# A change to a kernel

A Trainium2 kernel in Tile. Each change is traced through the code before it is run; then its result is given, and at the end why.

## The inputs

From the reference program:

~~~python
kernel_name = 'mk_hybrid_d1_jaxref_r4_43a904'
~~~

The reference program's inputs, by name, type and shape:

~~~text
L0_attn_a_x: float32 [2, 1024, 512]
L0_attn_a_W_qkv: float32 [1536, 512]
L0_attn_a_b_qkv: float32 [1536]
L0_attn_a_W_out: float32 [512, 512]
L0_attn_a_b_out: float32 [512]
L0_attn_b_w_qkv: float32 [512, 1536]
L0_attn_b_b_qkv: float32 [1536]
L0_attn_b_w_proj: float32 [512, 512]
L0_attn_b_b_proj: float32 [512]
L0_ffn_w_gate: float32 [2048, 512]
L0_ffn_w_up: float32 [2048, 512]
L0_ffn_w_down: float32 [512, 2048]
~~~

## The kernel

This version passes the check below. Parts that the changes do not touch are left out, as marked.

~~~python
from contextlib import ExitStack, nullcontext
import concourse.bass as bass
import concourse.tile as tile
from concourse import bass_isa, mybir
from concourse.masks import make_identity
from concourse._compat import with_exitstack
FP = mybir.dt.float32
HP = mybir.dt.float16
BF = mybir.dt.bfloat16
I32 = mybir.dt.int32
AF = mybir.ActivationFunctionType
ALU = mybir.AluOpType
AX = mybir.AxisListType
PSUM = bass.MemoryType.PSUM
DRAM = bass.MemoryType.DRAM
NB, S, C = 2, 1024, 512
HID = 2048
TB = 512
RS = 32.0 ** -0.5
NEG = -float(2.0 ** 100)
QKV_AT = [(-2.6, 0.5), (0.5, 2.2), (2.2, 5.0), (7.0, 11.5), (12.6, 16.2), (16.8, 20.2), (20.8, 24.2), (24.8, 28.2)]
S_AT, T_AT = (-1.4, -0.6), (0.1, 1.0)
RINGS = (7, 3)
LOAD_AT = -1.98
PREP2_AT = (5.0, 11.5)
SUM_J = 1
BUFS = {"xn": 2, "x1": 6, "v": 4, "p": 2, "phl": 2, "so": 3, "tmp": 2, "hl": 2, "ot": 5, "wa": 2, "gu": 3, "wd": 3, "th": 2, "gh": 4}
PREP_AT = (-1.0, 3.8)
FFN_AT = [(4, 0.0), (8, 0.9), (12, 1.55), (16, 2.9), (20, 3.55), (24, 4.9), (28, 5.55), (32, 6.9), (36, 8.01)]
QUEUES = {"split": "sync", "stage": "sync", "w1": "sync", "x": "sync", "wq": "sync", "qkst": "sync", "vst": "sync", "qkld": "sync", "vld": "sync", "mt": "sync", "wo": "sync", "wg": "sync", "wd": "sync", "out": "sync", "c": "sync"}
MANUAL = {mybir.EngineType.PE}
HI = "ap"
P_LN, P_EVAC, P_ATT, P_ATD, P_FIN = 100, 300, 200, 0, 100
XS = 1024.0
PSC = 16384.0
@with_exitstack
def tile_two_layers(ctx, tc, x, w1, bp1, bv1, bo1, w2, bp2, bv2, bo2, wgu, wd, out):
    nc = tc.nc
    pool = lambda name, bufs, **k: ctx.enter_context(tc.tile_pool(name=name, bufs=bufs, **k))
    cst = pool("cst", 1)
    lay = pool("lay", 1)
    ring = pool("ring", 1)
    st = pool("st", 2)
    xnp = pool("xn", BUFS["xn"])
    x1p = pool("x1", BUFS["x1"])
    xtp = pool("xt", 1)
    stp = pool("stg", 1)
    vp = pool("v", BUFS["v"])
    pp = pool("p", BUFS["p"])
    phl = pool("phl", BUFS["phl"])
    sop = pool("so", 1)
    tmp = pool("tmp", BUFS["tmp"])
    hlp = pool("hl", BUFS["hl"])
    otp = pool("ot", BUFS["ot"])
    wap = pool("wa", BUFS["wa"])
    gup = pool("gu", BUFS["gu"])
    wdp = pool("wd", BUFS["wd"])
    thp = pool("th", BUFS["th"])
    ghp = pool("gh", BUFS["gh"])
    drs = pool("drs", 1, space=DRAM)
# ... lines 61 to 65 left out
    QUEUE = {k: getattr(nc, v) for k, v in QUEUES.items()}
    ident = cst.tile([128, 128], FP, tag="ident", name="ident")
    make_identity(nc, ident)
    identh = cst.tile([128, 128], HP, tag="identh", name="identh")
    nc.gpsimd.tensor_copy(identh, ident)
    maskS = cst.tile([128, 640], BF, tag="maskS", name="maskS")
# ... lines 72 to 74 left out
    sel = cst.tile([8, 4, 32], HP, tag="sel", name="sel")
    nc.vector.tensor_tensor(sel, ident[0:8, 0:4].unsqueeze(2).to_broadcast([8, 4, 32]),
                            ident[0:8, 4:8].unsqueeze(2).to_broadcast([8, 4, 32]), ALU.add)
    psc = cst.tile([2, TB], HP, tag="psc", name="psc")
    nc.gpsimd.memset(psc, PSC)
    mhalf = cst.tile([128, 1], FP, tag="mhalf", name="mhalf")
    nc.gpsimd.memset(mhalf, -0.5)
    half = cst.tile([128, 1], FP, tag="half", name="half")
    nc.gpsimd.memset(half, 0.5)
    NK, NQ = RINGS
    kst = [ring.tile([128, 4, TB], HP, tag=f"k{i}", name=f"k{i}") for i in range(NK)]
    qst = [ring.tile([128, 4, TB], HP, tag=f"q{i}", name=f"q{i}") for i in range(NQ)]
    ws1 = drs.tile([8, 128, 2, 2, 512], HP, tag="ws1", name="ws1")
    ws2 = drs.tile([8, 128, 2, 2, 512], HP, tag="ws2", name="ws2")
    wsg = drs.tile([16, 128, 2, 2, 512], HP, tag="wsg", name="wsg")
    wsd = drs.tile([8, 128, 2, 2, 512], HP, tag="wsd", name="wsd")
    xmid = drs.tile([NB * S, C], FP, tag="xmid", name="xmid")
    def pow2(f, inv, a):
        n = a.shape[-1]
        t = st.tile([128, 4], FP, tag="p2", name="p2", bufs=2)
        nc.vector.tensor_scalar(t[:, :n], a, 1e-30, None, ALU.max)
        nc.vector.tensor_scalar(f.bitcast(I32), t[:, :n].bitcast(I32), 0x7F800000, None, ALU.bitwise_and)
        nc.vector.reciprocal(inv, f)
    def split_chunk(src, dst, sc, into=gup, tag="gu", hi="pp"):
        o = into.tile([128, 2, 2, 512], HP, tag=tag, name="wsplit")
        for sub in range(2):
            if hi[sub] == "a":
                nc.scalar.activation(o[:, sub, 0, :], src[:, sub, :], AF.Copy, scale=sc[sub])
            else:
                nc.gpsimd.tensor_scalar(o[:, sub, 0, :], src[:, sub, :], sc[sub], 0.0, ALU.mult, ALU.add)
            nc.vector.scalar_tensor_tensor(o[:, sub, 1, :], src[:, sub, :], sc[sub], o[:, sub, 0, :],
                                           ALU.mult, ALU.subtract)
        QUEUE["split"].dma_start(dst, o)
        return o
    def stage(src, c):
        t = wdp.tile([128, 2, 512], FP, tag="wd", name="wstage")
        QUEUE["stage"].dma_start(t, src[:, c * 1024:(c + 1) * 1024].rearrange("p (s n) -> p s n", s=2))
        return t
    def amax(dst, src):
        nc.vector.tensor_reduce(dst, src, AX.X, ALU.max, apply_absolute_value=True)
    def ssq(dst, src):
        j = tmp.tile([128, 512], FP, tag="t", name="sqj")
        for sub in range(2):
            nc.scalar.activation(j, src[:, sub, :], AF.Square, accum_out=dst[:, sub:sub + 1])
    def allmax(pk, n):
        ar = st.tile([128, 4], FP, tag="ar", name="ar")
        nc.gpsimd.partition_all_reduce(ar[:, 0:n], pk[:, 0:n], 128, bass_isa.ReduceOp.max)
        return ar
    def root(a):
        nc.gpsimd.tensor_tensor(a, a, half, ALU.pow)
    def attn_scales(am, bpt, L):
        pk = st.tile([128, 4], FP, tag="pk", name="pk")
        nc.vector.tensor_reduce(pk[:, 0:1], am[:, 0:12], AX.X, ALU.max)
        amax(pk[:, 1:2], bpt)
        ar = allmax(pk, 2)
        root(ar[:, 0:1])
        nc.vector.scalar_tensor_tensor(ar[:, 1:2], ar[:, 0:1], 512.0, ar[:, 1:2], ALU.mult, ALU.add)
        f = lay.tile([128, 2], FP, tag=f"f{L}", name=f"f{L}")
        inv = lay.tile([128, 2], FP, tag=f"inv{L}", name=f"inv{L}")
        pow2(f, inv, ar[:, 0:2])
        sc = lay.tile([128, 12], FP, tag=f"sc{L}", name=f"sc{L}")
# ... lines 136 to 145 left out
        bt = lay.tile([128, 8], FP, tag=f"bt{L}", name=f"bt{L}")
# ... lines 147 to 155 left out
    def out_scales(am, r, L):
        pk = st.tile([128, 4], FP, tag="pk", name="pko")
        nc.vector.tensor_reduce(pk[:, 0:1], am, AX.X, ALU.max)
        ar = allmax(pk, 1)
        root(ar[:, 0:1])
        f = lay.tile([128, 2], FP, tag=f"fo{L}", name=f"fo{L}")
        pow2(f[:, 0:1], f[:, 1:2], ar[:, 0:1])
        nc.vector.tensor_scalar(r["swo"], f[:, 1:2], 2.0 ** 13, None, ALU.mult)
        nc.vector.tensor_scalar(r["co"], r["fb"], f[:, 0:1], 2.0 ** -24, ALU.mult, ALU.mult)
    def load_bp(L):
        t = lay.tile([128, 12], FP, tag=f"bp{L}", name=f"bp{L}")
        nc.sync.dma_start(t, bp2 if L else bp1)
        return t
    def load_bv(L):
        r = rr[L]
        r["bv"] = lay.tile([128, 512], FP, tag="bv", name=f"bv{L}")
        nc.sync.dma_start(r["bv"], (bv2 if L else bv1).to_broadcast([128, 512]))
        nc.vector.tensor_scalar(r["bv"], r["bv"], r["s"], None, ALU.mult)
    def load_bo(L):
        rr[L]["bo"] = lay.tile([128, 512], FP, tag="bo", name=f"bo{L}")
        nc.sync.dma_start(rr[L]["bo"], (bo2 if L else bo1).to_broadcast([128, 512]))
    def view(t):
        return t.rearrange("p s n -> p (s n)").rearrange("p (s n) -> p s n", s=2)
    def load_attn1():
        bpt = load_bp(0)
        hold = []
        for c in range(8):
            if c < 4:
                t = vp.tile([128, 2, 512], FP, tag="v", name="w1v")
            else:
                t = pp.tile([128, 2, 512], FP, tag="pf", name="w1p") if c < 6 else \
                    wdp.tile([128, 2, 512], FP, tag="wd", name="w1d")
            QUEUE["w1"].dma_start(t, w1[:, c * 1024:(c + 1) * 1024].rearrange("p (s n) -> p s n", s=2))
            hold.append(t)
        return hold, bpt
    def scale_attn1(hold, bpt):
        am = lay.tile([128, 16], FP, tag="am", name="am1")
        for c in range(6):
            ssq(am[:, 2 * c:2 * c + 2], hold[c])
        r = attn_scales(am[:, 0:12], bpt, 0)
        for c in range(6, 8):
            ssq(am[:, 2 * c:2 * c + 2], hold[c])
        out_scales(am[:, 12:16], r, 0)
        r["ws"] = ws1
        return r
    def prep_attn2_units():
        u = []
        am = lay.tile([128, 16], FP, tag="am", name="am2")
        for c in range(8):
            u.append(lambda c=c: ssq(am[:, 2 * c:2 * c + 2], stage(w2, c)))
        def scales():
            r = attn_scales(am[:, 0:12], load_bp(1), 1)
            out_scales(am[:, 12:16], r, 1)
            r["ws"] = ws2
            rr[1] = r
        def split(c):
            k = rr[1]["swo"] if c >= 6 else rr[1]["sw"]
            split_chunk(stage(w2, c), ws2[c], (k, k))
        u.append(scales)
        for c in range(8):
            u.append(lambda c=c: split(c))
        return u
    def prep_ffn_units(rf):
        u = []
        for q in range(4):
            z = {}
            am = lay.tile([128, 2, 4], FP, tag=f"amf{q % 2}", name=f"amf{q}")
            amd = lay.tile([128, 4], FP, tag=f"amd{q % 2}", name=f"amd{q}")
            sc = lay.tile([128, 5], FP, tag=f"scf{q}", name=f"scf{q}")
            fd = lay.tile([128, 2], FP, tag=f"fd{q}", name=f"fd{q}")
            rf[q] = {"ct": sc[:, 3:4], "cd": sc[:, 4:5]}
            def load(q=q, z=z):
                t = stp.tile([128, 2, 2, 512], FP, tag="stg", name="wst2")
                z["t"] = [t[:, 0], t[:, 1]]
                for c in range(4):
                    src = wgu[:, (4 * q + c) * 1024:(4 * q + c + 1) * 1024].rearrange("p (s n) -> p s n", s=2)
                    if c < 2:
                        QUEUE["stage"].dma_start(z["t"][c], src)
                    else:
                        z["t"].append(stage(wgu, 4 * q + c))
            u.append(load)
            for c in range(4):
                u.append(lambda c=c, am=am, z=z: amax(am[:, :, c], z["t"][c]))
            def scales(am=am, sc=sc, q=q):
                pk = st.tile([128, 4], FP, tag="pk", name="pkf")
                nc.vector.tensor_reduce(pk[:, 0:2], am, AX.X, ALU.max)
                ar = allmax(pk, 2)
                f = lay.tile([128, 2], FP, tag=f"ff{q % 2}", name="ff")
                inv = lay.tile([128, 2], FP, tag=f"invf{q % 2}", name="invf")
                pow2(f, inv, ar[:, 0:2])
                nc.vector.tensor_scalar(sc[:, 0:2], inv, 2.0 ** 13, None, ALU.mult)
                nc.vector.tensor_scalar(sc[:, 3:4], f[:, 0:1], 2.0 ** -24, None, ALU.mult)
                nc.vector.tensor_scalar(sc[:, 4:5], f[:, 0:1], f[:, 1:2], 2.0 ** -8, ALU.mult, ALU.mult)
            u.append(scales)
            for c in range(4):
                u.append(lambda c=c, z=z, sc=sc, q=q: split_chunk(z["t"][c], wsg[4 * q + c], (sc[:, 0:1], sc[:, 1:2]),
                                                                  hi=HI))
            def down1(z=z, amd=amd, q=q):
                z["d"] = [stage(wd, 2 * q + c) for c in range(2)]
                for c in range(2):
                    ssq(amd[:, 2 * c:2 * c + 2], z["d"][c])
            def down2(z=z, amd=amd, sc=sc, fd=fd):
                pk = st.tile([128, 4], FP, tag="pk", name="pkd")
                nc.vector.tensor_reduce(pk[:, 0:1], amd, AX.X, ALU.max)
                ar = allmax(pk, 1)
                root(ar[:, 0:1])
                pow2(fd[:, 0:1], fd[:, 1:2], ar[:, 0:1])
                nc.vector.tensor_scalar(sc[:, 2:3], fd[:, 1:2], 2.0 ** 13, None, ALU.mult)
                nc.vector.tensor_scalar(sc[:, 4:5], sc[:, 4:5], fd[:, 0:1], None, ALU.mult)
            u += [down1, down2]
            for c in range(2):
                u.append(lambda c=c, z=z, sc=sc, q=q: split_chunk(z["d"][c], wsd[2 * q + c], (sc[:, 2:3], sc[:, 2:3]),
                                                                  hi=HI))
        return u
    def ahead(offset):
        return tc.high_priority(offset) if offset else nullcontext()
    def three(ps, lhs, rhs, n):
        m = 3 * n
        i = 0
        for k in range(n):
            if k:
                yield
            for a, b in ((0, 0), (0, 1), (1, 0)):
                nc.tensor.matmul(ps, lhsT=lhs(k, a), rhs=rhs(k, b), start=(i == 0), stop=(i == m - 1))
                i += 1
    def steps_of(w, n, f):
        it = []
        def step():
            if not it:
                it.append(f())
            next(it[0], None)
        return [(w / n, step)] * n
    def norm(src):
        with ahead(P_LN):
            s6 = st.tile([128, 6], FP, tag="s6", name="s6", bufs=3)
            nc.vector.bn_stats(s6, src)
            mv = st.tile([128, 2], FP, tag="mv", name="mv", bufs=3)
            nc.vector.bn_aggr(mv, s6)
            a = st.tile([128, 2], FP, tag="lna", name="lna", bufs=3)
            nc.vector.tensor_scalar(a[:, 0:1], mv[:, 0:1], -1.0, None, ALU.mult)
            nc.vector.tensor_scalar(a[:, 1:2], mv[:, 1:2], 1e-5, None, ALU.add)
            rs = st.tile([128, 1], FP, tag="lnr", name="lnr", bufs=3)
            nc.gpsimd.tensor_tensor(rs, a[:, 1:2], mhalf, ALU.pow)
            xn = xnp.tile([128, 512], FP, tag="xn", name="xn")
            nc.gpsimd.tensor_scalar(xn, src, a[:, 0:1], rs, ALU.add, ALU.mult)
        return xn
    def turn(xn, xT, tt):
        with ahead(P_LN):
            ps = psS.tile([128, 4, 128], FP, tag="s", name="psx")
            for k in range(4):
                nc.tensor.transpose(ps[:, k, :], xn[:, k * 128:(k + 1) * 128], ident)
            cols = slice(tt * 128, (tt + 1) * 128)
            nc.scalar.activation(xT[:, :, 0, cols], ps, AF.Copy, scale=XS)
            nc.vector.scalar_tensor_tensor(xT[:, :, 1, cols], ps, XS, xT[:, :, 0, cols], ALU.mult, ALU.subtract)
    steps = [(L, b, k) for L in range(2) for b in range(NB) for k in range(2)]
    K, Q, V, O, QD, VD = {}, {}, {}, {}, {}, {}
    def row0(n):
        L, b, k = steps[n]
        return b * S + k * TB
    def load_x(n, tt, into, tag):
        src = x if steps[n][0] == 0 else xmid
        xt = into.tile([128, 512], FP, tag=tag, name="xin")
        QUEUE["x"].dma_start(xt, src[row0(n) + tt * 128: row0(n) + (tt + 1) * 128, :])
        return xt
    def split(dst, t):
        nc.gpsimd.tensor_scalar(dst[:, 0, :], t, 1.0, 0.0, ALU.mult, ALU.add)
        nc.gpsimd.tensor_tensor(dst[:, 1, :], t, dst[:, 0, :], ALU.subtract)
    def qkv(n, given=None):
        u = []
        z = {}
        def ln(tt):
            z["xn", tt] = norm(given["x"][tt] if given else load_x(n, tt, xnp, "xin"))
        def lnt(tt):
            if tt == 0:
                z["xT"] = xtp.tile([128, 4, 2, TB], HP, tag="xtq", name=f"xtq{n}")
            turn(z["xn", tt], z["xT"], tt)
        def weights(c):
            if given:
                return given["w"](c)
            t = wap.tile([128, 2, 2, 512], HP, tag="wa", name="wqkv")
            QUEUE["wq"].dma_start(t, rr[steps[n][0]]["ws"][c])
            return t
        def qk(g, which):
            r = rr[steps[n][0]]
            if which == 0:
                z["w", g] = weights(g)
            xT, w = z["xT"], z["w", g]
            ps = psD.tile([128, 512], FP, tag="d", name="psqk")
            yield from three(ps, lambda k, a: w[:, which, a, k * 128:(k + 1) * 128],
                  lambda k, a: xT[:, k, a, :], 4)
            t = tmp.tile([128, 512], FP, tag="t", name="qkt")
            with ahead(P_EVAC):
                nc.scalar.activation(t, ps, AF.Identity, scale=r["cq" if which == 0 else "ck"],
                                     bias=r["bias"][:, 2 * g + which:2 * g + which + 1])
            hl = hlp.tile([128, 2, 512], HP, tag="hl", name="hl")
            split(hl, t)
            d = drr.tile([4, 2, 32, 512], HP, tag="qd", name="qd")
            QUEUE["qkst"].dma_start(d[:, 0, :, :], hl[:, 0, :])
            QUEUE["qkst"].dma_start(d[:, 1, :, :], hl[:, 1, :])
            QD[n, g, which] = d
        def v(tt):
            r = rr[steps[n][0]]
            if tt == 0:
                if steps[n][1:] == (0, 0):
                    load_bv(steps[n][0])
                z["wv"] = [weights(4), weights(5)]
                VD[n] = drr.tile([128, 4, 2, 512], HP, tag="vd", name="vd", bufs=4)
            xT, wv = z["xT"], z["wv"]
            ps = psD.tile([128, 512], FP, tag="d", name="psv")
            yield from three(ps, lambda k, a: xT[:, k, a, tt * 128:(tt + 1) * 128],
                  lambda k, a: wv[k // 2][:, k % 2, a, :], 4)
            t = tmp.tile([128, 512], FP, tag="t", name="vt")
            with ahead(P_EVAC):
                nc.vector.scalar_tensor_tensor(t, ps, r["ck"], r["bv"], ALU.mult, ALU.add)
            hl = hlp.tile([128, 2, 512], HP, tag="hl", name="hlv")
            split(hl, t)
            QUEUE["vst"].dma_start(VD[n][:, tt], hl)
        a = [(0.25, lambda tt=tt: ln(tt)) for tt in range(4)]
        b = [(0.25, lambda tt=tt: lnt(tt)) for tt in range(4)]
        u += [a[0], a[1], b[0], a[2], b[1], a[3], b[2], b[3]]
        for g in range(4):
            for w in range(2):
                u += steps_of(1, 4, lambda g=g, w=w: qk(g, w))
            if g == 1:
                for tt in range(4):
                    u += steps_of(1, 4, lambda tt=tt: v(tt))
        return u
    def load_qk(n, g):
        for which in range(2):
            d = QD.pop((n, g, which))
            both = d.rearrange("h r d n -> (r d) h n")
            hi = d[:, 0, :, :].rearrange("h d n -> d h n")
            if which == 0:
                q = qst[(4 * n + g) % NQ]
                Q[n, g] = q
                QUEUE["qkld"].dma_start(q[0:64, :, :], both)
                QUEUE["qkld"].dma_start(q[64:96, :, :], hi)
            else:
                kk = kst[(4 * n + g) % NK]
                K[n, g] = kk
                QUEUE["qkld"].dma_start(kk[0:32, :, :], hi)
                QUEUE["qkld"].dma_start(kk[32:96, :, :], both)
    def load_v(n, i):
        if i == 0:
            V[n] = []
        t = vp.tile([128, 4, 2, 256], HP, tag="v", name=f"v{n}_{i}")
        QUEUE["vld"].dma_start(t, VD[n][:, :, :, i * 256:(i + 1) * 256])
        V[n].append(t)
    ST = {}
    def s_unit(n, g, i, p):
        L, b, blk = steps[n]
        r, nk = rr[L], blk + 1
        if (n, g) not in ST:
            ST[n, g] = [st.tile([128, 4, 4, 2], FP, tag="bst", name="bst"),
                        st.tile([128, 4, 4, 2], FP, tag="sst", name="sst")]
        bst, sst = ST[n, g]
        q = Q[n, g]
        kk = K[n - nk + 1 + p, g]
        diag = p == nk - 1
        w = (i + 1) * 128 if diag else 512
        msk = maskS[:, 640 - w:640] if diag else maskS[:, 0:512]
        for h in range(4):
            if h:
                yield
            ps = psS.tile([128, 512], FP, tag="s", name="pss")
            with ahead(P_ATT):
                nc.tensor.matmul(ps[:, :w], lhsT=q[0:96, h, i * 128:(i + 1) * 128],
                                 rhs=kk[0:96, h, 0:w], start=True, stop=True)
            so = sop.tile([128, 512], FP, tag="so", name="so", bufs=BUFS["so"])
            bb = bst[:, i, h, p:p + 1]
            with ahead(P_ATD):
                nc.vector.tensor_tensor_reduce(out=so[:, :w], in0=ps[:, :w], in1=msk, op0=ALU.add,
                                               op1=ALU.min, scale=r["nal"], scalar=3.0e38, accum_out=bb)
                nc.scalar.activation(so[:, :w], so[:, :w], AF.Exp, scale=-1.0, bias=bb,
                                     accum_out=sst[:, i, h, p:p + 1])
    def s_fin(n, g):
        L, b, blk = steps[n]
        r, nk = rr[L], blk + 1
        bst, sst = ST[n, g]
        q = Q[n, g]
        m = st.tile([128, 4, 2, 4], HP, tag="mr", name="mr")
        m1, m2 = m[:, :, 0, :], m[:, :, 1, :]
        with ahead(P_FIN):
            if nk == 2:
                bm = st.tile([128, 4, 4], FP, tag="bm", name="bm")
                nc.vector.tensor_tensor(bm, bst[:, :, :, 0], bst[:, :, :, 1], ALU.min)
            else:
                bm = bst[:, :, :, 0]
            nc.vector.tensor_scalar(m1, bm, r["cm"], None, ALU.mult)
            nc.vector.scalar_tensor_tensor(m2, bm, r["cm"], m1, ALU.mult, ALU.subtract)
        yield
        with ahead(P_FIN):
            mt = rows(m, "mt")
            for t in range(2):
                QUEUE["mt"].dma_start(q[96 + t:97 + t, :, :], mt[4 * t:4 * t + 4, :])
        ST[n, g] = (bst, sst, m1, m2)
    def rows(m, tag):
        pm = psT.tile([8, 4, 128], HP, tag="s", name="pm")
        for i in range(4):
            nc.tensor.transpose(pm[:, i, :], m[:, i].rearrange("p t h -> p (t h)"), identh)
        mt = st.tile([8, TB], HP, tag=tag, name="mt", bufs=2 if tag == "mt" else 1)
        nc.scalar.copy(mt, pm.rearrange("p a b -> p (a b)"))
        return mt
    def s_sum(n, g):
# ... lines 460 to 462 left out
        bh = st.tile([128, 4, 4], FP, tag="bh", name="bh")
        nc.vector.tensor_tensor(bh, m1, m2, ALU.add)
        dl = st.tile([128, nk, 4, 4], FP, tag=f"dl{nk}", name="dl")
# ... lines 466 to 468 left out
        sm = st.tile([128, 4, 4], FP, tag="sm", name="sm")
# ... lines 470 to 474 left out
        ri = st.tile([128, 4, 2, 4], HP, tag="ri", name="ri")
# ... lines 476 to 480 left out
        prb = psT.tile([128, 512], FP, tag="s", name="prb")
        nc.tensor.matmul(prb, lhsT=sel.rearrange("p a b -> p (a b)"), rhs=rt, start=True, stop=True)
        rb = tmp.tile([128, 512], FP, tag="rb", name="rb", bufs=1)
        nc.scalar.activation(rb, prb, AF.Copy, scale=2.0 ** -28)
        ST[n, g] = rb
    PA, PH, LAST = {}, {}, {}
    def geo(n, j):
        dj = j - 4 * steps[n][2]
        q0 = dj * 128 if dj > 0 else 0
        return dj, q0, 512 - q0
    def t_unit(n, g, j):
# ... lines 492 to 496 left out
        hl = phl.tile([128, 2, 4, 512], HP, tag="phl", name="phl")
        PH[n, g, j] = hl
        for hp in range(2):
            pf = pp.tile([128, 2, 512], FP, tag="pf", name="pf")
            for h2 in range(2):
# ... lines 502 to 504 left out
                pt = psT.tile([128, 512], FP, tag="s", name="pst")
# ... lines 506 to 517 left out
    def av_unit(n, g, j):
        blk = steps[n][2]
        nj = 4 * (blk + 1)
        if j == 0:
            PA[n, g] = psA.tile([128, 512], FP, tag="a", name="pa")
        pa = PA[n, g]
        dj, q0, w = geo(n, j)
        hl = PH.pop((n, g, j))
# ... lines 526 to 535 left out
    def av_end(n, g):
        of = tmp.tile([128, 512], FP, tag="t", name="of")
        nc.vector.tensor_tensor(of, PA.pop((n, g)), ST.pop((n, g)), ALU.mult)
        o = otp.tile([128, 2, 512], HP, tag="o", name=f"o{n}_{g}")
        nc.gpsimd.tensor_scalar(o[:, 0, :], of, 1.0, 0.0, ALU.mult, ALU.add)
        LAST[n] = nc.gpsimd.tensor_tensor(o[:, 1, :], of, o[:, 0, :], ALU.subtract)
        O[n, g] = o
    def s_stream(k):
        n, g = k // 4, k % 4
        nk = steps[n][2] + 1
        u = []
        for i in range(4):
            for p in range(nk):
                u += steps_of(4, 4, lambda i=i, p=p: s_unit(n, g, i, p))
        return u + steps_of(2, 2, lambda: s_fin(n, g))
    def t_stream(k):
        n, g = k // 4, k % 4
        nj = 4 * (steps[n][2] + 1)
        u = []
        extra = steps_of(1, 3, lambda: s_sum(n, g))
        for j in range(nj + 1):
            t = steps_of(4, 4, lambda j=j: t_unit(n, g, j)) if j < nj else []
            v = steps_of(2, 3, lambda j=j: av_unit(n, g, j - 1)) if j else []
            u += t + v
            if extra and j >= SUM_J:
                u += [extra.pop(0)] if j < nj - 1 else extra
                if j >= nj - 1:
                    extra = []
        u.append((0.1, lambda: av_end(n, g)))
        return u
    def ffn(n, rf):
        L, b, k = steps[n]
        src = x if L == 0 else xmid
        dst = out if L == 1 else xmid
        z = {"x1": [], "wo": [], "gh": [], "wd": []}
        u = []
        def proj(tt):
# ... lines 573 to 575 left out
            if tt == 0:
                z["xT"] = xtp.tile([128, 4, 2, TB], HP, tag="xtf", name=f"xtf{n}")
                for i in range(2):
                    t = gup.tile([128, 2, 2, 512], HP, tag="gu", name="wo")
                    QUEUE["wo"].dma_start(t, r["ws"][6 + i])
                    z["wo"].append(t)
            wo = z["wo"]
            xr = x1p.tile([128, 512], FP, tag="x1", name="x1")
            QUEUE["x"].dma_start(xr, src[row0(n) + tt * 128: row0(n) + (tt + 1) * 128, :])
            with tc.issue_after(LAST[n].ins):
                nc.gpsimd.tensor_tensor(xr, xr, r["bo"], ALU.add)
            ps = psD.tile([128, 512], FP, tag="d", name="pso")
            yield from three(ps, lambda k, a: O[n, k][:, a, tt * 128:(tt + 1) * 128],
                  lambda k, a: wo[k // 2][:, k % 2, a, :], 4)
            with ahead(P_EVAC):
                nc.vector.scalar_tensor_tensor(xr, ps, r["co"], xr, ALU.mult, ALU.add)
            z["x1"].append(xr)
            z["xn", tt] = norm(xr)
        def gate_up(qt, c):
            xT = z["xT"]
            w = gup.tile([128, 2, 2, 512], HP, tag="gu", name="wgut")
            QUEUE["wg"].dma_start(w, wsg[4 * qt + c])
            pg = psD.tile([128, 512], FP, tag="d", name="pg")
            yield from three(pg, lambda k, a: w[:, 0, a, k * 128:(k + 1) * 128], lambda k, a: xT[:, k, a, :], 4)
            th = thp.tile([128, 512], FP, tag="th", name="th")
            with ahead(P_EVAC):
                nc.scalar.activation(th, pg, AF.Tanh, scale=rf[qt]["ct"])
                nc.vector.scalar_tensor_tensor(th, th, 1.0, pg, ALU.add, ALU.mult)
            yield
            pu = psD.tile([128, 512], FP, tag="d", name="pu")
            yield from three(pu, lambda k, a: w[:, 1, a, k * 128:(k + 1) * 128], lambda k, a: xT[:, k, a, :], 4)
            with ahead(P_EVAC):
                nc.vector.scalar_tensor_tensor(th, th, 2.0 ** -52, pu, ALU.mult, ALU.mult)
            hl = ghp.tile([128, 2, 512], HP, tag="gh", name="gh")
            nc.gpsimd.tensor_scalar(hl[:, 0, :], th, 1.0, 0.0, ALU.mult, ALU.add)
            nc.vector.tensor_tensor(hl[:, 1, :], th, hl[:, 0, :], ALU.subtract)
            z["gh"].append(hl)
        def down(qt, tt):
            if tt == 0:
                z["wds"] = []
                for i in range(2):
                    t = wdp.tile([128, 2, 2, 512], HP, tag="wd", name="wdt")
                    QUEUE["wd"].dma_start(t, wsd[2 * qt + i])
                    z["wds"].append(t)
            gh, wds, x1 = z["gh"][4 * qt:4 * qt + 4], z["wds"], z["x1"][tt]
            ps = psD.tile([128, 512], FP, tag="d", name="psd")
            yield from three(ps, lambda k, a: gh[k][:, a, tt * 128:(tt + 1) * 128],
                  lambda k, a: wds[k // 2][:, k % 2, a, :], 4)
            with ahead(P_EVAC):
                nc.vector.scalar_tensor_tensor(x1, ps, rf[qt]["cd"], x1, ALU.mult, ALU.add)
            if qt == 3:
                QUEUE["out"].dma_start(dst[row0(n) + tt * 128: row0(n) + (tt + 1) * 128, :], x1)
        for tt in range(4):
            u.append(steps_of(1, 4, lambda tt=tt: proj(tt)))
        for tt in range(4):
            u.append([(0.25, lambda tt=tt: turn(z["xn", tt], z["xT"], tt))])
        for qt in range(4):
            for c in range(4):
                u.append(steps_of(2, 8, lambda qt=qt, c=c: gate_up(qt, c)))
            for tt in range(4):
                u.append(steps_of(1, 4, lambda qt=qt, tt=tt: down(qt, tt)))
        return u
    xs0 = [load_x(0, tt, x1p, "x1") for tt in range(4)]
    hold, bpt1 = load_attn1()
    for kk in kst:
        QUEUE["c"].dma_start(kk[96:98, :, :], psc.unsqueeze(1).to_broadcast([2, 4, TB]))
    rr = [None, None]
    N = len(steps)
    NS = 4 * N
    rf = {}
    def split1(c):
        k = rr[0]["swo"] if c >= 6 else rr[0]["sw"]
        return split_chunk(hold[c], ws1[c], (k, k), wap, "wa", hi="aa")
    line = []
    def put(lo, hi, u, rank):
        tot = sum(w for w, _ in u)
        a = 0
        for w, f in u:
            line.append((lo + (hi - lo) * (a + 0.5 * w) / tot, rank, len(line), f))
            a += w
    def one(u):
        return [(1, f) for f in u]
    def scale1():
        rr[0] = scale_attn1(hold, bpt1)
    for n in range(N):
        u = qkv(n, {"x": xs0, "w": split1} if n == 0 else None)
        lo, hi = QKV_AT[n]
        if n == 0:
            put(-3.0, -2.9, u[:8], 0)
            put(-2.8, -2.7, one([scale1]), 0)
            u = u[8:]
        put(lo, hi, u, 2)
        ends = [t for t, _, _, _ in line[-len(u):]][-48:][3::4]
        for g in range(4):
            done = ends[2 * g + 1 if g < 2 else 2 * g + 5]
            t = max(4 * n + g + LOAD_AT, done + 0.01)
            put(t, t, one([lambda n=n, g=g: load_qk(n, g)]), 3)
        for i in range(2):
            t = max(4 * n - 0.9 + i, ends[7] + 0.01)
            put(t, t, one([lambda n=n, i=i: load_v(n, i)]), 3)
    for k in range(NS):
        n, g = k // 4, k % 4
        put(k + S_AT[0], k + S_AT[1], s_stream(k), 0)
        put(k + T_AT[0], k + T_AT[1], t_stream(k), 1)
    put(-0.3, -0.1, one([lambda: split1(6), lambda: split1(7)]), 2)
    put(*PREP_AT, one(prep_ffn_units(rf)), 4)
    put(*PREP2_AT, one(prep_attn2_units()), 4)
    fq = []
    for n in range(N):
        u = ffn(n, rf)
        p, t, rest = u[0:4], u[4:8], u[8:]
        d = [fq.pop() for _ in range(4)][::-1] if n else []
        head = p[0:2] + [t[0], p[2], t[1], p[3], t[2], t[3]]
        if d:
            head = [p[0], d[0], p[1], d[1], t[0], p[2], d[2], t[1], p[3], d[3], t[2], t[3]]
        fq += head + rest
    fq = [e for u in fq for e in u]
    ftot = sum(w for w, _ in fq) / N
    done = 0.0
    for w, f in fq:
        i = 0
        while done / ftot >= FFN_AT[i + 1][1]:
            i += 1
        (t0, f0), (t1, f1) = FFN_AT[i:i + 2]
        t = t0 + (t1 - t0) * (done / ftot - f0) / (f1 - f0)
        put(t + 0.01, t + 0.01, [(1, f)], 2)
        done += w
    with tc.manual_schedule(engines=MANUAL) if MANUAL else nullcontext():
        for _, _, _, f in sorted(line, key=lambda t: t[:3]):
            f()
_INS = ["x", "w1", "bp1", "bv1", "bo1", "w2", "bp2", "bv2", "bo2", "wgu", "wd"]
def _attn_layout(wt, b, wo):
    import numpy as np
    t = wt.reshape(4, 128, 3, 4, 128)
    qk = t[:, :, 0:2].transpose(1, 3, 2, 0, 4).reshape(128, 4096)
    v = t[:, :, 2].transpose(1, 0, 2, 3).reshape(128, 2048)
    o = wo.reshape(4, 128, 512).transpose(1, 0, 2).reshape(128, 2048)
    w = np.ascontiguousarray(np.concatenate([qk, v, o], axis=1))
    b3 = b.reshape(3, 4, 128)
    bp = np.concatenate([b3[0:2].transpose(2, 1, 0).reshape(128, 8), b3[2].transpose(1, 0)], axis=1)
    return w, np.ascontiguousarray(bp), np.ascontiguousarray(b[1024:].reshape(1, 512))
def kernel(**inputs):
    import numpy as np
# ... lines 719 to 723 left out
    gu = np.stack([a["L0_ffn_w_gate"], a["L0_ffn_w_up"]]).reshape(2, 16, 128, 4, 128)
    wgu = np.ascontiguousarray(gu.transpose(4, 1, 0, 3, 2).reshape(128, 16 * 1024))
    wd = np.ascontiguousarray(a["L0_ffn_w_down"].T.reshape(16, 128, 512).transpose(1, 0, 2).reshape(128, 8192))
# ... lines 727 to 735 left out
    args = [nc.dram_tensor(n, arrays[n].shape, mybir.dt.from_np(arrays[n].dtype), kind="ExternalInput").ap()
            for n in _INS]
    o = nc.dram_tensor("out", (NB * S, C), FP, kind="ExternalOutput").ap()
# ... lines 739 to 743 left out
~~~

## The check

Each version is built for the chip and then run in the instruction-level simulator with its race detector on. The run must end, and the outputs must be finite and agree with the reference within bounds. A version can fail by a data race, a semaphore race, a deadlock, NaN or inf, wrong values, a read of memory that it has not written, or a refusal by the build. The simulator fills memory that was never written with NaN and refuses most reads of bytes that still belong to an earlier tile. Tile gives a tile its slot at its first write; tiles of one tag take their slots in the order in which the code first writes them, while other ready work may be reordered; a deadlock over slots is found when the kernel is built.

## Change 1, to the kernel above

~~~diff
--- before.py
+++ after.py
@@ -18,14 +18,17 @@
 TB = 512
 RS = 32.0 ** -0.5
 NEG = -float(2.0 ** 100)
-QKV_AT = [(-2.6, 0.5), (0.5, 2.2), (2.2, 5.0), (7.0, 11.5), (12.6, 16.2), (16.8, 20.2), (20.8, 24.2), (24.8, 28.2)]
+QKV_AT = [(-2.5, 1.3), (2, 2), (2.2, 5.0), (7.0, 11.5), (12.6, 16.2), (16.8, 20.2), (20.8, 24.2), (24.8, 28.2)]
 S_AT, T_AT = (-1.4, -0.6), (0.1, 1.0)
 RINGS = (7, 3)
 LOAD_AT = -1.98
-PREP2_AT = (5.0, 11.5)
+PREP2_AT = (8.2, 13.5)
 SUM_J = 1
-BUFS = {"xn": 2, "x1": 6, "v": 4, "p": 2, "phl": 2, "so": 3, "tmp": 2, "hl": 2, "ot": 5, "wa": 2, "gu": 3, "wd": 3, "th": 2, "gh": 4}
-PREP_AT = (-1.0, 3.8)
+WO_AT = (0.2, 0.6)
+FIN_D, LN_W = 0.08, 0.4
+HEAD = "p0 d0 p1 d1 p2 t0 d2 p3 t1 d3 t2 t3"
+BUFS = {"xq": 2, "xf": 2, "x1": 6, "v": 4, "p": 2, "phl": 2, "so": 3, "tmp": 2, "hl": 2, "ot": 5, "wa": 2, "gu": 3, "wd": 3, "th": 2, "gh": 4}
+PREP_AT = (0.0, 3.0)
 FFN_AT = [(4, 0.0), (8, 0.9), (12, 1.55), (16, 2.9), (20, 3.55), (24, 4.9), (28, 5.55), (32, 6.9), (36, 8.01)]
 QUEUES = {"split": "sync", "stage": "sync", "w1": "sync", "x": "sync", "wq": "sync", "qkst": "sync", "vst": "sync", "qkld": "sync", "vld": "sync", "mt": "sync", "wo": "sync", "wg": "sync", "wd": "sync", "out": "sync", "c": "sync"}
 MANUAL = {mybir.EngineType.PE}
@@ -41,7 +44,8 @@
     lay = pool("lay", 1)
     ring = pool("ring", 1)
     st = pool("st", 2)
-    xnp = pool("xn", BUFS["xn"])
+    xqp = pool("xq", BUFS["xq"])
+    xfp = pool("xf", BUFS["xf"])
     x1p = pool("x1", BUFS["x1"])
     xtp = pool("xt", 1)
     stp = pool("stg", 1)
@@ -215,58 +219,56 @@
         for c in range(8):
             u.append(lambda c=c: split(c))
         return u
-    def prep_ffn_units(rf):
-        u = []
-        for q in range(4):
-            z = {}
-            am = lay.tile([128, 2, 4], FP, tag=f"amf{q % 2}", name=f"amf{q}")
-            amd = lay.tile([128, 4], FP, tag=f"amd{q % 2}", name=f"amd{q}")
-            sc = lay.tile([128, 5], FP, tag=f"scf{q}", name=f"scf{q}")
-            fd = lay.tile([128, 2], FP, tag=f"fd{q}", name=f"fd{q}")
-            rf[q] = {"ct": sc[:, 3:4], "cd": sc[:, 4:5]}
-            def load(q=q, z=z):
-                t = stp.tile([128, 2, 2, 512], FP, tag="stg", name="wst2")
-                z["t"] = [t[:, 0], t[:, 1]]
-                for c in range(4):
-                    src = wgu[:, (4 * q + c) * 1024:(4 * q + c + 1) * 1024].rearrange("p (s n) -> p s n", s=2)
-                    if c < 2:
-                        QUEUE["stage"].dma_start(z["t"][c], src)
-                    else:
-                        z["t"].append(stage(wgu, 4 * q + c))
-            u.append(load)
-            for c in range(4):
-                u.append(lambda c=c, am=am, z=z: amax(am[:, :, c], z["t"][c]))
-            def scales(am=am, sc=sc, q=q):
-                pk = st.tile([128, 4], FP, tag="pk", name="pkf")
-                nc.vector.tensor_reduce(pk[:, 0:2], am, AX.X, ALU.max)
-                ar = allmax(pk, 2)
-                f = lay.tile([128, 2], FP, tag=f"ff{q % 2}", name="ff")
-                inv = lay.tile([128, 2], FP, tag=f"invf{q % 2}", name="invf")
-                pow2(f, inv, ar[:, 0:2])
-                nc.vector.tensor_scalar(sc[:, 0:2], inv, 2.0 ** 13, None, ALU.mult)
-                nc.vector.tensor_scalar(sc[:, 3:4], f[:, 0:1], 2.0 ** -24, None, ALU.mult)
-                nc.vector.tensor_scalar(sc[:, 4:5], f[:, 0:1], f[:, 1:2], 2.0 ** -8, ALU.mult, ALU.mult)
-            u.append(scales)
-            for c in range(4):
-                u.append(lambda c=c, z=z, sc=sc, q=q: split_chunk(z["t"][c], wsg[4 * q + c], (sc[:, 0:1], sc[:, 1:2]),
-                                                                  hi=HI))
-            def down1(z=z, amd=amd, q=q):
-                z["d"] = [stage(wd, 2 * q + c) for c in range(2)]
-                for c in range(2):
-                    ssq(amd[:, 2 * c:2 * c + 2], z["d"][c])
-            def down2(z=z, amd=amd, sc=sc, fd=fd):
-                pk = st.tile([128, 4], FP, tag="pk", name="pkd")
-                nc.vector.tensor_reduce(pk[:, 0:1], amd, AX.X, ALU.max)
-                ar = allmax(pk, 1)
-                root(ar[:, 0:1])
-                pow2(fd[:, 0:1], fd[:, 1:2], ar[:, 0:1])
-                nc.vector.tensor_scalar(sc[:, 2:3], fd[:, 1:2], 2.0 ** 13, None, ALU.mult)
-                nc.vector.tensor_scalar(sc[:, 4:5], sc[:, 4:5], fd[:, 0:1], None, ALU.mult)
-            u += [down1, down2]
-            for c in range(2):
-                u.append(lambda c=c, z=z, sc=sc, q=q: split_chunk(z["d"][c], wsd[2 * q + c], (sc[:, 2:3], sc[:, 2:3]),
-                                                                  hi=HI))
-        return u
+    class Prep:
+        def __init__(self, q):
+            self.q = q
+            self.am = lay.tile([128, 2, 4], FP, tag=f"amf{q % 2}", name=f"amf{q}")
+            self.amd = lay.tile([128, 4], FP, tag=f"amd{q % 2}", name=f"amd{q}")
+            self.sc = lay.tile([128, 5], FP, tag=f"scf{q}", name=f"scf{q}")
+            self.fd = lay.tile([128, 2], FP, tag=f"fd{q}", name=f"fd{q}")
+            self.t, self.d, self.w = [], [], []
+            rf[q] = {"ct": self.sc[:, 3:4], "cd": self.sc[:, 4:5]}
+        def load(self, c):
+            if c < 2:
+                if c == 0:
+                    self.st = stp.tile([128, 2, 2, 512], FP, tag="stg", name="wst2")
+                self.t.append(self.st[:, c])
+                src = wgu[:, (4 * self.q + c) * 1024:(4 * self.q + c + 1) * 1024]
+                QUEUE["stage"].dma_start(self.t[c], src.rearrange("p (s n) -> p s n", s=2))
+            else:
+                self.t.append(stage(wgu, 4 * self.q + c))
+        def loadd(self, i):
+            self.d.append(stage(wd, 2 * self.q + i))
+        def amax(self, c):
+            amax(self.am[:, :, c], self.t[c])
+        def scales(self):
+            q, sc = self.q, self.sc
+            pk = st.tile([128, 4], FP, tag="pk", name="pkf")
+            nc.vector.tensor_reduce(pk[:, 0:2], self.am, AX.X, ALU.max)
+            ar = allmax(pk, 2)
+            f = lay.tile([128, 2], FP, tag=f"ff{q % 2}", name="ff")
+            inv = lay.tile([128, 2], FP, tag=f"invf{q % 2}", name="invf")
+            pow2(f, inv, ar[:, 0:2])
+            nc.vector.tensor_scalar(sc[:, 0:2], inv, 2.0 ** 13, None, ALU.mult)
+            nc.vector.tensor_scalar(sc[:, 3:4], f[:, 0:1], 2.0 ** -24, None, ALU.mult)
+            nc.vector.tensor_scalar(sc[:, 4:5], f[:, 0:1], f[:, 1:2], 2.0 ** -8, ALU.mult, ALU.mult)
+        def split(self, c):
+            sc = self.sc
+            self.w.append(split_chunk(self.t[c], wsg[4 * self.q + c], (sc[:, 0:1], sc[:, 1:2]), hi=HI))
+        def sum(self, i):
+            ssq(self.amd[:, 2 * i:2 * i + 2], self.d[i])
+        def scaled(self):
+            sc, fd = self.sc, self.fd
+            pk = st.tile([128, 4], FP, tag="pk", name="pkd")
+            nc.vector.tensor_reduce(pk[:, 0:1], self.amd, AX.X, ALU.max)
+            ar = allmax(pk, 1)
+            root(ar[:, 0:1])
+            pow2(fd[:, 0:1], fd[:, 1:2], ar[:, 0:1])
+            nc.vector.tensor_scalar(sc[:, 2:3], fd[:, 1:2], 2.0 ** 13, None, ALU.mult)
+            nc.vector.tensor_scalar(sc[:, 4:5], sc[:, 4:5], fd[:, 0:1], None, ALU.mult)
+        def splitd(self, i):
+            k = self.sc[:, 2:3]
+            self.w.append(split_chunk(self.d[i], wsd[2 * self.q + i], (k, k), hi=HI))
     def ahead(offset):
         return tc.high_priority(offset) if offset else nullcontext()
     def three(ps, lhs, rhs, n):
@@ -285,7 +287,7 @@
                 it.append(f())
             next(it[0], None)
         return [(w / n, step)] * n
-    def norm(src):
+    def norm(src, xn):
         with ahead(P_LN):
             s6 = st.tile([128, 6], FP, tag="s6", name="s6", bufs=3)
             nc.vector.bn_stats(s6, src)
@@ -296,7 +298,6 @@
             nc.vector.tensor_scalar(a[:, 1:2], mv[:, 1:2], 1e-5, None, ALU.add)
             rs = st.tile([128, 1], FP, tag="lnr", name="lnr", bufs=3)
             nc.gpsimd.tensor_tensor(rs, a[:, 1:2], mhalf, ALU.pow)
-            xn = xnp.tile([128, 512], FP, tag="xn", name="xn")
             nc.gpsimd.tensor_scalar(xn, src, a[:, 0:1], rs, ALU.add, ALU.mult)
         return xn
     def turn(xn, xT, tt):
@@ -320,18 +321,21 @@
     def split(dst, t):
         nc.gpsimd.tensor_scalar(dst[:, 0, :], t, 1.0, 0.0, ALU.mult, ALU.add)
         nc.gpsimd.tensor_tensor(dst[:, 1, :], t, dst[:, 0, :], ALU.subtract)
+    WQ = {}
     def qkv(n, given=None):
-        u = []
         z = {}
         def ln(tt):
-            z["xn", tt] = norm(given["x"][tt] if given else load_x(n, tt, xnp, "xin"))
+            xt = given["x"][tt] if n == 0 else load_x(n, tt, xqp, "xq")
+            z["xn", tt] = norm(xt, xt)
         def lnt(tt):
             if tt == 0:
-                z["xT"] = xtp.tile([128, 4, 2, TB], HP, tag="xtq", name=f"xtq{n}")
+                z["xT"] = xtp.tile([128, 4, 2, TB], HP, tag="xtf" if n == 1 else "xtq", name=f"xtq{n}")
             turn(z["xn", tt], z["xT"], tt)
         def weights(c):
-            if given:
-                return given["w"](c)
+            if n < 2:
+                if n == 0:
+                    WQ[c] = given["w"](c)
+                return WQ[c]
             t = wap.tile([128, 2, 2, 512], HP, tag="wa", name="wqkv")
             QUEUE["wq"].dma_start(t, rr[steps[n][0]]["ws"][c])
             return t
@@ -372,14 +376,9 @@
             QUEUE["vst"].dma_start(VD[n][:, tt], hl)
         a = [(0.25, lambda tt=tt: ln(tt)) for tt in range(4)]
         b = [(0.25, lambda tt=tt: lnt(tt)) for tt in range(4)]
-        u += [a[0], a[1], b[0], a[2], b[1], a[3], b[2], b[3]]
-        for g in range(4):
-            for w in range(2):
-                u += steps_of(1, 4, lambda g=g, w=w: qk(g, w))
-            if g == 1:
-                for tt in range(4):
-                    u += steps_of(1, 4, lambda tt=tt: v(tt))
-        return u
+        qks = [[steps_of(1, 4, lambda g=g, w=w: qk(g, w)) for w in range(2)] for g in range(4)]
+        vs = [steps_of(1, 4, lambda tt=tt: v(tt)) for tt in range(4)]
+        return [a[0], a[1], b[0], a[2], b[1], a[3], b[2], b[3]], qks, vs
     def load_qk(n, g):
         for which in range(2):
             d = QD.pop((n, g, which))
@@ -547,7 +546,7 @@
         for i in range(4):
             for p in range(nk):
                 u += steps_of(4, 4, lambda i=i, p=p: s_unit(n, g, i, p))
-        return u + steps_of(2, 2, lambda: s_fin(n, g))
+        return u
     def t_stream(k):
         n, g = k // 4, k % 4
         nj = 4 * (steps[n][2] + 1)
@@ -575,7 +574,9 @@
                 load_bo(L)
             if tt == 0:
                 z["xT"] = xtp.tile([128, 4, 2, TB], HP, tag="xtf", name=f"xtf{n}")
-                for i in range(2):
+                if n == 0:
+                    z["wo"] = wo1
+                for i in range(2 if n else 0):
                     t = gup.tile([128, 2, 2, 512], HP, tag="gu", name="wo")
                     QUEUE["wo"].dma_start(t, r["ws"][6 + i])
                     z["wo"].append(t)
@@ -590,11 +591,14 @@
             with ahead(P_EVAC):
                 nc.vector.scalar_tensor_tensor(xr, ps, r["co"], xr, ALU.mult, ALU.add)
             z["x1"].append(xr)
-            z["xn", tt] = norm(xr)
+            z["xn", tt] = norm(xr, xfp.tile([128, 512], FP, tag="xf", name="xn"))
         def gate_up(qt, c):
             xT = z["xT"]
-            w = gup.tile([128, 2, 2, 512], HP, tag="gu", name="wgut")
-            QUEUE["wg"].dma_start(w, wsg[4 * qt + c])
+            if n == 0:
+                w = prep[qt].w[c]
+            else:
+                w = gup.tile([128, 2, 2, 512], HP, tag="gu", name="wgut")
+                QUEUE["wg"].dma_start(w, wsg[4 * qt + c])
             pg = psD.tile([128, 512], FP, tag="d", name="pg")
             yield from three(pg, lambda k, a: w[:, 0, a, k * 128:(k + 1) * 128], lambda k, a: xT[:, k, a, :], 4)
             th = thp.tile([128, 512], FP, tag="th", name="th")
@@ -612,8 +616,8 @@
             z["gh"].append(hl)
         def down(qt, tt):
             if tt == 0:
-                z["wds"] = []
-                for i in range(2):
+                z["wds"] = prep[qt].w[4:6] if n == 0 else []
+                for i in range(2 if n else 0):
                     t = wdp.tile([128, 2, 2, 512], HP, tag="wd", name="wdt")
                     QUEUE["wd"].dma_start(t, wsd[2 * qt + i])
                     z["wds"].append(t)
@@ -630,10 +634,23 @@
         for tt in range(4):
             u.append([(0.25, lambda tt=tt: turn(z["xn", tt], z["xT"], tt))])
         for qt in range(4):
+            pre = [[] for _ in range(5)]
+            if n == 0:
+                p = prep[qt]
+                pre[0] = ([lambda p=p: p.split(0)] if qt == 0 else []) + [lambda p=p: p.split(1), lambda p=p: p.split(2)]
+                pre[1] = [lambda p=p: p.split(3), lambda p=p: p.loadd(1), lambda p=p: p.sum(0), lambda p=p: p.sum(1)]
+                pre[2] = [p.scaled, lambda p=p: p.splitd(0)]
+                pre[3] = [lambda p=p: p.splitd(1)]
+                if qt < 3:
+                    o = prep[qt + 1]
+                    pre[2] += [lambda o=o, c=c: o.load(c) for c in range(3)]
+                    pre[3] += [lambda o=o: o.load(3), lambda o=o: o.loadd(0)]
+                    pre[3] += [lambda o=o, c=c: o.amax(c) for c in range(4)]
+                    pre[4] = [o.scales, lambda o=o: o.split(0)]
             for c in range(4):
-                u.append(steps_of(2, 8, lambda qt=qt, c=c: gate_up(qt, c)))
+                u.append([(0, f) for f in pre[c]] + steps_of(2, 8, lambda qt=qt, c=c: gate_up(qt, c)))
             for tt in range(4):
-                u.append(steps_of(1, 4, lambda qt=qt, tt=tt: down(qt, tt)))
+                u.append([(0, f) for f in pre[4] if tt == 0] + steps_of(1, 4, lambda qt=qt, tt=tt: down(qt, tt)))
         return u
     xs0 = [load_x(0, tt, x1p, "x1") for tt in range(4)]
     hold, bpt1 = load_attn1()
@@ -645,7 +662,8 @@
     rf = {}
     def split1(c):
         k = rr[0]["swo"] if c >= 6 else rr[0]["sw"]
-        return split_chunk(hold[c], ws1[c], (k, k), wap, "wa", hi="aa")
+        ring = (gup, "gu") if c >= 4 else (wap, "wa")
+        return split_chunk(hold[c], ws1[c], (k, k), *ring, hi="aa")
     line = []
     def put(lo, hi, u, rank):
         tot = sum(w for w, _ in u)
@@ -657,37 +675,47 @@
         return [(1, f) for f in u]
     def scale1():
         rr[0] = scale_attn1(hold, bpt1)
+    parts = [qkv(n, {"x": xs0, "w": split1} if n == 0 else None) for n in range(N)]
+    put(-3.0, -2.9, parts[0][0], 0)
+    put(-2.8, -2.7, one([scale1]), 0)
+    put(-2.69, -2.6, parts[1][0], 0)
+    last = {}
     for n in range(N):
-        u = qkv(n, {"x": xs0, "w": split1} if n == 0 else None)
+        if n == 1:
+            continue
         lo, hi = QKV_AT[n]
-        if n == 0:
-            put(-3.0, -2.9, u[:8], 0)
-            put(-2.8, -2.7, one([scale1]), 0)
-            u = u[8:]
+        if n:
+            put(lo - LN_W, lo, parts[n][0], 0)
+        u = []
+        ms = (0, 1) if n == 0 else (n,)
+        for g in range(4):
+            for m in ms:
+                u += parts[m][1][g][0] + parts[m][1][g][1]
+                last[m, g] = parts[m][1][g][1][-1][1]
+            if g == 1:
+                for m in ms:
+                    u += [e for v in parts[m][2] for e in v]
+                    last[m, "v"] = parts[m][2][3][-1][1]
         put(lo, hi, u, 2)
-        ends = [t for t, _, _, _ in line[-len(u):]][-48:][3::4]
-        for g in range(4):
-            done = ends[2 * g + 1 if g < 2 else 2 * g + 5]
-            t = max(4 * n + g + LOAD_AT, done + 0.01)
-            put(t, t, one([lambda n=n, g=g: load_qk(n, g)]), 3)
-        for i in range(2):
-            t = max(4 * n - 0.9 + i, ends[7] + 0.01)
-            put(t, t, one([lambda n=n, i=i: load_v(n, i)]), 3)
     for k in range(NS):
         n, g = k // 4, k % 4
         put(k + S_AT[0], k + S_AT[1], s_stream(k), 0)
+        (_, f), _ = steps_of(2, 2, lambda n=n, g=g: s_fin(n, g))
+        put(k + S_AT[1], k + S_AT[1], one([f]), 0)
+        put(k + S_AT[1] + FIN_D, k + S_AT[1] + FIN_D, one([f]), 0)
         put(k + T_AT[0], k + T_AT[1], t_stream(k), 1)
-    put(-0.3, -0.1, one([lambda: split1(6), lambda: split1(7)]), 2)
-    put(*PREP_AT, one(prep_ffn_units(rf)), 4)
+    wo1 = []
+    put(*WO_AT, one([lambda: wo1.append(split1(6)), lambda: wo1.append(split1(7))]), 2)
+    prep = [Prep(q) for q in range(4)]
+    put(*PREP_AT, one([lambda c=c: prep[0].load(c) for c in range(4)] + [lambda: prep[0].loadd(0)]
+                      + [lambda c=c: prep[0].amax(c) for c in range(4)] + [prep[0].scales]), 4)
     put(*PREP2_AT, one(prep_attn2_units()), 4)
     fq = []
     for n in range(N):
         u = ffn(n, rf)
         p, t, rest = u[0:4], u[4:8], u[8:]
         d = [fq.pop() for _ in range(4)][::-1] if n else []
-        head = p[0:2] + [t[0], p[2], t[1], p[3], t[2], t[3]]
-        if d:
-            head = [p[0], d[0], p[1], d[1], t[0], p[2], d[2], t[1], p[3], d[3], t[2], t[3]]
+        head = [{"p": p, "t": t, "d": d}[e[0]][int(e[1])] for e in HEAD.split() if d or e[0] != "d"]
         fq += head + rest
     fq = [e for u in fq for e in u]
     ftot = sum(w for w, _ in fq) / N
@@ -700,6 +728,36 @@
         t = t0 + (t1 - t0) * (done / ftot - f0) / (f1 - f0)
         put(t + 0.01, t + 0.01, [(1, f)], 2)
         done += w
+    groups = []
+    for e in sorted((e for e in line if e[1] == 2), key=lambda t: t[:3]):
+        if groups and groups[-1][-1][3] is e[3]:
+            groups[-1].append(e)
+        else:
+            same = [q for q in groups[-40:] if q[0][3] is e[3]]
+            if same:
+                same[0].append(e)
+            else:
+                groups.append([e])
+    line = [e for e in line if e[1] != 2]
+    ends = {}
+    starts = [q[0][0] for q in groups if len(q) > 1]
+    m = 0
+    for q in groups:
+        t0 = q[0][0]
+        t1 = t0
+        if len(q) > 1:
+            m += 1
+            t1 = starts[m] if m < len(starts) else t0 + 0.1
+        for i, e in enumerate(q):
+            line.append((t0 + (t1 - t0) * i / len(q), 2, len(line), e[3]))
+        ends[q[0][3]] = line[-1][0]
+    for n in range(N):
+        for g in range(4):
+            t = max(4 * n + g + LOAD_AT, ends[last[n, g]] + 0.005)
+            put(t, t, one([lambda n=n, g=g: load_qk(n, g)]), 3)
+        for i in range(2):
+            t = max(4 * n - 0.9 + i, ends[last[n, "v"]] + 0.005)
+            put(t, t, one([lambda n=n, i=i: load_v(n, i)]), 3)
     with tc.manual_schedule(engines=MANUAL) if MANUAL else nullcontext():
         for _, _, _, f in sorted(line, key=lambda t: t[:3]):
             f()
~~~

### Trace

1. Hunks in order.
 - Constants: `QKV_AT`, `PREP2_AT`, `PREP_AT`, `WO_AT`, `HEAD` and `FIN_D` move work in trace order. `BUFS` swaps `xn` for `xq`/`xf`.
 - Pools: `xqp`, `xfp`.
 - `class Prep` replaces `prep_ffn_units`. It touches tags `stg`, `wd`, `gu`, `amf*`, `amd*`, `scf*`, and now keeps every split result in `self.w`.
 - `norm(src, xn)`: the caller names the destination.
 - `qkv`: block 1 shares weights through `WQ`, and its `xT` uses tag `xtf`.
 - `s_stream`: `s_fin` becomes two separate entries.
 - `ffn`: for n == 0, `wo`, the gate/up weights and `wds` are SBUF tiles already made, not loads.
 - `pre` lists place Prep calls between gates.
 - `split1`: chunks 4 to 7 use tag `gu`.
 - Main: blocks 0 and 1 interleave. Rank-2 entries are regrouped and load times come from `ends`.

2. Space. The old `xn` pool carried tags `xn` and `xin`, 2 slots each of 2 KiB. The new pools carry `xq` and `xf`, 2 slots each of 2 KiB. The printed changes leave the sum as it was.

3. Does the in-place `norm(xt, xt)` damage its input? `bn_stats` reads `src` first, and the last instruction reads and writes each element at the same place. The residual is loaded afresh into `xr`. Four `xq` loads over 2 slots follow a0 a1 b0 a2 b1 a3, so xn0 is freed by b0 before the third load.

4. Names in `Prep`. Inside the method `amax`, the bare name resolves to the enclosing function's `amax`, since class scope is not visible in method bodies. `st.tile` is the closure's pool, distinct from `self.st`. `rf` and `prep` are bound before the calls run.

5. `WQ` order. For each g the loop adds block 0's units, then block 1's, so `WQ[g]` exists before block 1 takes it. `WQ[4]` and `WQ[5]` are made in block 0's `v(0)`. `wa` has 2 slots for chunks 0, 1, 2, 3: chunk 2 needs chunk 0's slot, whose readers (both blocks, g = 0) are traced before. This holds.

6. Regrouping. Entries with the same `step` join, and the group is spread up to the start of the next group of several steps. Could `turn(3)` of block 0 precede the end of `proj(3)`? With p3 starting at a, the next gate starts at most 1.75 units later, so the last p3 step falls at or before a + 1.31, while t3 is at a + 1.5. `z["xn", 3]` exists by then.

7. Loads. `load_qk(0,0)` runs at max(-1.98, about -2.2) = -1.98, before the scores at -1.4. For g = 2 the projection ends near 0.35 and its scores start at 0.6. For g = 3, the load stands at 1.02 against 1.6. The ring q0 is rewritten by k = 3 at 1.02, after `t_stream(0)` ends at 1.0. The second `s_fin` step runs at k - 0.52, before T at k + 0.1. These orders stand. The bufs of tag `qd` are in left-out lines and are not judged.

8. `PREP2_AT`. 17 units over 8.2 to 13.5 put the split of chunk c at 8.2 + 5.3(9.5 + c)/17: 11.16 for c = 0, 12.72 for c = 5. Block 4 first takes chunk 0 near 12.6 and chunks 4, 5 near 13.8. The writes to `ws2` are traced first.

9. `xf` has 2 slots, and HEAD traces p2 before t0. The third xn is written on GpSimd, which is not in `MANUAL`. The transposes of t0 on TensorE do not need p2's norm, so they run and free slot 0. No cycle.

10. `wd`, 3 slots, block 0. Chunks 6, 7 of `hold` go at 0.3 and 0.5; t2, t3, d0 then take all three slots. `loadd(1)` takes t2's slot after `split(2)`; the next `load(2)` takes t3's after `split(3)`; `load(3)` takes d0's after `splitd(0)`; `loadd(0)` takes d1's after `splitd(1)`. Each release is traced earlier. The `stg` tile is reused after `split(0)` and `split(1)`. Nothing sticks.

11. `gu`, 3 slots, block 0. WQ4, WQ5 and wo6 fill the ring; wo7 at 0.5 takes WQ4's slot after both blocks' v units (end near 0.03). At qt = 0, `split(0)` takes the free slot and splits 1, 2 take the wo slots after p3. `split(3)` takes w0's after gate 0, `splitd(0)` w1's after gate 1, `splitd(1)` w2's after gate 2, and the next `split(0)` w3's after gate 3. The following `split(1)` and `split(2)` need w4's and w5's slots, freed by the four downs. Inside block 0 the ring turns.

12. The seam between blocks 0 and 1. At qt = 3, `z["wds"] = prep[qt].w[4:6]` holds w4 and w5 in two `gu` slots. `d = [fq.pop() for _ in range(4)]` moves block 0's last downs into block 1's head: `p0 d0 p1 d1 p2 t0 d2 p3 t1 d3 t2 t3`. So p0 of block 1 is traced before d0. Which slots are free then? w3's, after gate 3: exactly one, since qt = 3 adds no next `split(0)`.

13. At p0, n = 1, `for i in range(2 if n else 0)` takes two `gu` tiles and loads them from `ws1[6]` and `ws1[7]`. The first fills the free slot. The second must wait until w4 or w5 is released, and both are read up to d3 by `wds[k // 2]`. The first version kept the down weights in `wd`, so `gu` was clear here.

14. Can TensorE get to d0..d3 first? `MANUAL = {mybir.EngineType.PE}` keeps TensorE in traced order, and the Trainium skill's TensorE page likewise says matmuls stay in program order. The matmuls of p0 use `wo[k // 2]`; k = 2 and 3 need the second tile. They wait for its load, the load waits for the slot, and the slot waits for matmuls behind p0 in the TensorE order. Does the regrouping swap p0 and d0? Groups keep the order of their first entries, and each group of several steps, such as p0 or d0, ends before the next such group starts. The cycle is closed.

15. Do other `gu` users relieve it? Prep2's first split comes at 11.16, p0 of block 1 near 8, and another user would only take slots. `BUFS["gu"]` is 3 on both sides.

16. Forecast: the slot cycle on `gu` at the block 0/1 seam does not depend on timing, so it should be met on every schedule, at the build. No printed line showed an earlier refusal, and no unordered access was found. The left-out parts of `proj` would have to alter the wo tiles to break the cycle, and their printed use is plain.

Verdict before the run: it deadlocks (chance of passing: 5 in 100).

### Result

The version deadlocked.

~~~text
DeadlockException: Deadlock detected!
Tile x1_5956 (needed by I-5957, InstDMACopy from kernel.py::585) is waiting for a slot of tag 'x1' (without tag= or offset=, a tile's tag is its name) of pool 'x1' (bufs=6); all of that tag's slots are held by x1_2547, x1_2599, x1_2686, x1_2773, x1_5701, x1_5825.
Tile bv1_9391 (needed by I-9392, InstDMACopy from kernel.py::176) is waiting for a slot of tag 'bv' of pool 'lay' (bufs=1); all of that tag's slots are held by bv0_633.
Tile bo1_14201 (needed by I-14202, InstDMACopy from kernel.py::180) is waiting for a slot of tag 'bo' of pool 'lay' (bufs=1); all of that tag's slots are held by bo0_2544.
Tile wqkv_5918 (needed by I-5919, InstDMACopy from kernel.py::340) is waiting for a slot of tag 'wa' of pool 'wa' (bufs=2); all of that tag's slots are held by wqkv_5513, wqkv_5916.
Tile wstage_6302 (needed by I-6303, InstDMACopy from kernel.py::115) is waiting for a slot of tag 'wd' of pool 'wd' (bufs=3); all of that tag's slots are held by wstage_5804, wstage_5974, wstage_6148.
Tile wo_5699 (needed by I-5700, InstDMACopy from kernel.py::581) is waiting for a slot of tag 'gu' of pool 'gu' (bufs=3); all of that tag's slots are held by wo_5697, wsplit_5471, wsplit_5598.
If the tiles on a line above must be live at the same time, raise bufs= for their tag or give some of them another tag.
  line 797, in kernel: with tile.TileContext(nc, schedule_with_timeline_sim=True) as tc:
~~~

## Trying a fix

Steps 12 to 14 found this fault: on the `gu` line, wo_5699 is block 1's second `wo` tile, wo_5697 the first, and wsplit_5471 and wsplit_5598 are `prep[3].w[4:6]`. Only these two block a seam, so only quarter 3's down splits need another ring.

~~~diff
--- before.py
+++ after.py
@@ -269,5 +269,6 @@
         def splitd(self, i):
             k = self.sc[:, 2:3]
-            self.w.append(split_chunk(self.d[i], wsd[2 * self.q + i], (k, k), hi=HI))
+            ring = (wdp, "wd") if self.q == 3 else (gup, "gu")
+            self.w.append(split_chunk(self.d[i], wsd[2 * self.q + i], (k, k), *ring, hi=HI))
     def ahead(offset):
         return tc.high_priority(offset) if offset else nullcontext()
~~~

At qt = 3, `splitd(0)` takes the `wd` slot freed by `split(3)`, and `splitd(1)` takes the one freed by `splitd(0)`; d1's slot then serves prep2. All three `gu` slots are free after gate 3, so both `wo` tiles fit. Both tags hold 4 KiB tiles, so space is unchanged. The risk is a later fault that the deadlock hid, since nothing after this seam was scheduled to its end. Chance of passing: 82 in 100.

The patched version passed the check.

The pass confirms that two of three `gu` slots held across the seam were the stop, and that no second fault for the check lay behind it; the patched version was not run on a chip. The patch cures the fault, keeps the reuse of split tiles and `HEAD`, and adds no space. It gives up staging room: quarter 3's down weights hold two of the three `wd` slots up to d3, leaving one for prep2's first stages.

## Why change 1 failed

The rule that decides is in the message: a tile waits until its tag has a free slot. Here 2 + 2 = 4 `gu` tiles must be live for three slots, because `MANUAL` keeps TensorE in traced order and p0 stands before the downs. Before the change, `down` loaded `wdt` from `wsd` into tag `wd`, so block 0's down weights held no `gu` slot when the `wo` tiles were taken.

On a chip. The build stops while the instructions are being ordered, so no program exists and nothing reaches a chip.

The trace in hindsight. The forecast of the trace was right, and steps 12 to 14 decided it. Recounted: chunk 0 of the second layer is split at 8.2 + 5.3 · 9.5/17 = 11.16, the shared v units end at -2.5 + 3.8 · 16/24 = 0.03, and block 1's p0 falls at 49/53 of a block's work, about 8.15. The result settles step 16's doubt about the left-out lines of `proj`: they do not break the cycle. Step 7 leaves the bufs of tag `qd` open, and its claim on q0 leans on `t_unit`, partly left out. The patched version changes neither and passed.

To carry over. When a change keeps freshly made tiles as operands instead of reloading them under another tag, count that tag's live tiles where the next block's head is interleaved with the last block's tail. Compare the count with `bufs`, taking the order fixed by the manually scheduled engine.
